# A change to a kernel

A Trainium2 kernel in raw Bass. Each change is traced through the code before it is run; then its result is given, and at the end why.

## The inputs

From the reference program:

~~~python
kernel_name = 'mk_conv_seq_d4_conv_nhwc96_r2_2deded'
~~~

The reference program's inputs, by name, type and shape:

~~~text
x: float32 [8, 64, 64, 48]
L0_conv_w_qkv: float32 [48, 144]
L0_conv_b_qkv: float32 [144]
L0_conv_w_ln: float32 [48, 48]
L0_conv_b_ln: float32 [48]
L0_conv_bn_gamma: float32 [48]
L0_conv_bn_beta: float32 [48]
L0_conv_bn_mean: float32 [48]
L0_conv_bn_var: float32 [48]
L0_conv_w1: float32 [1, 1, 96, 96]
L0_conv_b1: float32 [96]
L0_conv_w2: float32 [3, 3, 96, 96]
L0_conv_b2: float32 [96]
L0_conv_w3: float32 [1, 1, 96, 48]
L0_conv_b3: float32 [48]
L1_conv_dw_kernel: float32 [3, 3, 1, 48]
L1_conv_dw_bias: float32 [48]
L1_conv_pw_kernel: float32 [1, 1, 48, 48]
L1_conv_pw_bias: float32 [48]
L1_conv_gamma: float32 [48]
L1_conv_beta: float32 [48]
L1_conv_moving_mean: float32 [48]
L1_conv_moving_var: float32 [48]
L2_conv_Wr: float32 [48, 4]
L2_conv_br: float32 [4]
L2_conv_Wpw: float32 [4, 48, 192]
L2_conv_bpw: float32 [4, 192]
L2_conv_Wdw: float32 [4, 3, 3, 192]
L2_conv_bdw: float32 [4, 192]
L2_conv_Wpwl: float32 [4, 192, 48]
L2_conv_bpwl: float32 [4, 48]
L2_conv_g1: float32 [192]
L2_conv_b1: float32 [192]
L2_conv_m1: float32 [192]
L2_conv_v1: float32 [192]
L2_conv_g2: float32 [192]
L2_conv_b2: float32 [192]
L2_conv_m2: float32 [192]
L2_conv_v2: float32 [192]
L2_conv_g3: float32 [48]
L2_conv_b3: float32 [48]
L2_conv_m3: float32 [48]
L2_conv_v3: float32 [48]
L3_conv_dw_kernel: float32 [3, 3, 1, 48]
L3_conv_dw_bias: float32 [48]
L3_conv_pw_kernel: float32 [1, 1, 48, 48]
L3_conv_pw_bias: float32 [48]
L3_conv_gamma: float32 [48]
L3_conv_beta: float32 [48]
L3_conv_moving_mean: float32 [48]
L3_conv_moving_var: float32 [48]
~~~

## The kernel

This version passes the check below. Parts that the changes do not touch are left out, as marked.

~~~python
from contextlib import ExitStack
import concourse.bass as bass
from concourse import mybir
F32 = mybir.dt.float32
F32R = mybir.dt.float32r
ALU = mybir.AluOpType
ACT = mybir.ActivationFunctionType
AX = mybir.AxisListType
IMAGES, H, W, C = 8, 64, 64, 48
C2 = 2 * C
TOKENS = H * W
PAIRS = H // 2
HALF = TOKENS // 2
WQ = 4
RUN = W // WQ
EXPERTS = 4
M = 192
M1 = 128
M2 = M - M1
TAPS = 9
WP = W + 2
BANK = 512
CHUNKS = TOKENS // BANK
PCHUNKS = HALF // BANK
ROWS = BANK // W
Q_AT, X_AT, K_AT, TOK = 0, C, 2 * C, 3 * C + 1
SUMS = 2 * C + 1
BN_EPS = 1e-3
SLOPE = 0.2
T_VAR, T_GAMMA, T_MEAN, T_BETA = 0, 4, 8, 12
L0, L1, L3, L2 = 0, 1, 2, 3
T_BLN, T_B3, T_B2, T_DWB1, T_PWB1, T_DWB3, T_PWB3 = 16, 17, 18, 19, 20, 21, 22
T_S1, T_S3, T_BPWL = 23, 35, 47
T_ROWS = 51
U_VAR, U_GAMMA, U_MEAN, U_BETA, U_BPW, U_BDW, U_WDW = 0, 2, 4, 6, 8, 12, 16
U_ROWS = U_WDW + EXPERTS * TAPS
Y_DW, Y_DWB, Y_B1, Y_B3 = 0, 2 * TAPS, 2 * TAPS + 2, 2 * TAPS + 4
Y_ALL = Y_B3 + 1
E_BOTTOM, E_OTHER, E_ALL = M1, M1 + M2, M1 + 3 * M2
# ... lines 40 to 43 left out
    def bank(self, k):
        return self.banks[k % 2]
    def take(self, pe, image, k):
        sem, each, nth = self.readers[k - 2]
        if k >= 2:
            pe.wait_ge(sem, image * each + nth)
        elif not isinstance(image, int) or image > 0:
            pe.wait_ge(sem, image * each)
        return self.banks[k % 2]
# ... lines 53 to 56 left out
        self.engine, self.image, self.k = engine, image, 0
# ... lines 58 to 63 left out
def columns(ap, offset, dims):
    return bass.AP(ap.tensor, ap.offset + offset, [list(ap.ap[0])] + [list(d) for d in dims])
# ... lines 66 to 68 left out
def conv_chain_kernel(nc, a, out):
    ctx = ExitStack()
    with ctx:
# ... lines 72 to 79 left out
        col96 = sb("col96", [C2, T_ROWS])
# ... lines 81 to 86 left out
        inv96, shift96 = sb("inv96", [C2, 4]), sb("shift96", [C2, 4])
# ... lines 88 to 99 left out
        w2_h, w2_l = sb("w2_h", [C2, TAPS, C2], F32R), sb("w2_l", [C2, TAPS, C2], F32R)
        w3eo = sb("w3eo", [C2, 2, C2])
        b2s = sb("b2s", [C2, 1])
# ... lines 103 to 115 left out
        prod, dyn = sb("prod", [128, Y_ALL, EXPERTS]), sb("dyn", [128, Y_ALL])
        wk, ew = sb("wk", [C2, E_ALL]), sb("ew", [C2, 2, E_ALL])
# ... lines 118 to 120 left out
        xcm = sb("xcm", [C2 + 1, RUN * 128])
        xq = sb("xq", [C2 + 1, 2, BANK])
        y1 = sb("y1", [C2, 2, BANK])
        y1_h, y1_l = sb("y1_h", [C2, H + 2, WP], F32R), sb("y1_l", [C2, H + 2, WP], F32R)
        y2 = [t[0:C2, :, :].rearrange("p a n -> p (a n)") for t in (xq, y1)]
        v = sb("v", [C2, 2, BANK])
        a_h = {n: sb(f"a_h{n}", [C2, PAIRS + 2, WP], F32R) for n in (L1, L3)}
        a_l = {n: sb(f"a_l{n}", [C2, PAIRS + 2, WP], F32R) for n in (L1, L3)}
        b_h, b_l = y1_h[:, 1:PAIRS + 1, :], y1_l[:, 1:PAIRS + 1, :]
        x2 = sb("x2", [C2, HALF])
# ... lines 131 to 142 left out
        banks = [ctx.enter_context(nc.psum_tensor(f"bank{n}", [128, BANK], F32)) for n in range(8)]
# ... lines 144 to 147 left out
        conv1_done, conv2_done, w3_done, l1_done = (sem(n) for n in ("conv1_done", "conv2_done", "w3_done", "l1_done"))
        rw_done, expand_done, project_done, l3_done, outt_done = (sem(n) for n in ("rw_done", "expand_done", "project_done", "l3_done", "outt_done"))
# ... lines 150 to 153 left out
        xq_ready, y1_slope, y1_max, y1h_ready, y1l_ready = (sem(n) for n in ("xq_ready", "y1_slope", "y1_max", "y1h_ready", "y1l_ready"))
        y2_slope, y2_ready, v_ready, ah1_ready, al1_ready = (sem(n) for n in ("y2_slope", "y2_ready", "v_ready", "ah1_ready", "al1_ready"))
        b1_copied, b3_copied = sem("b1_copied"), sem("b3_copied")
        x2_ready, mean_ready, rwz_ready, rw_ready = (sem(n) for n in ("x2_ready", "mean_ready", "rwz_ready", "rw_ready"))
        h1_ready, tap1_ready, h2_ready = (sem(n) for n in ("h1_ready", "tap1_ready", "h2_ready"))
        v3_affine, v3_ready, ah3_ready, al3_ready = (sem(n) for n in ("v3_affine", "v3_ready", "ah3_ready", "al3_ready"))
        sync_waits = sem("sync_waits")
        outc_ready, ot_ready, stored = sem("outc_ready"), sem("ot_ready"), sem("stored")
# ... lines 162 to 171 left out
        B_W3, B_L1, B_RW, B_HALO, B_E = 0, 4, 8, 9, 10
        ring_b = Ring(banks[2:4], [(v_ready, PCHUNKS, n + 1) for n in range(PCHUNKS)]
                      + [(x2_ready, PCHUNKS, n + 1) for n in range(PCHUNKS)]
                      + [(rwz_ready, 1, 1), (h1_ready, 14, 2)]
                      + [(h1_ready, 14, n + 3) for n in range(12)])
        C_1, C_2 = 0, 8
        ring_c = Ring(banks[4:6], [(y1_max, CHUNKS, n + 1) for n in range(CHUNKS)]
                      + [(y2_ready, CHUNKS, n + 1) for n in range(CHUNKS)])
        D_P, D_L3, D_OUT = 0, 4, 8
        ring_d = Ring(banks[6:8], [(v3_affine, PCHUNKS, n + 1) for n in range(PCHUNKS)]
                      + [(outc_ready, PCHUNKS, n + 1) for n in range(PCHUNKS)]
                      + [(ot_ready, 4, n + 1) for n in range(4)])
        UNIT_ROWS = 2 * ROWS
# ... lines 185 to 191 stand in the diff
                return h1b, dwb[:, r0:r0 + UNIT_ROWS, :], 1, r0
            r0 = (n - OTHER_UNITS) * UNIT_ROWS
            return h1a, dwa[:, r0:r0 + UNIT_ROWS, :], 0, r0
        def tap_input(n, t):
            src, _, _, r0 = unit(n)
            return src[:, r0 + t // 3:r0 + t // 3 + UNIT_ROWS, t % 3:t % 3 + W]
        def tap_of_step(s):
            pair, rest = divmod(s, 2 * (TAPS - 1))
# ... lines 200 to 209 stand in the diff
        def flat2(name):
            return a[name]
        bn_names = {L0: ("L0_conv_bn_var", "L0_conv_bn_gamma", "L0_conv_bn_mean", "L0_conv_bn_beta"),
                    L1: ("L1_conv_moving_var", "L1_conv_gamma", "L1_conv_moving_mean", "L1_conv_beta"),
                    L3: ("L3_conv_moving_var", "L3_conv_gamma", "L3_conv_moving_mean", "L3_conv_beta"),
                    L2: ("L2_conv_v3", "L2_conv_g3", "L2_conv_m3", "L2_conv_b3")}
        def both(r0, rows, src):
            load(tab96[r0:r0 + rows, :].rearrange("r (a c) -> r a c", a=2), twice(src))
# ... lines 218 to 243 left out
        for r0, rows, src in ((U_BPW, EXPERTS, a["L2_conv_bpw"]), (U_BDW, EXPERTS, a["L2_conv_bdw"]),
                              (U_WDW, EXPERTS * TAPS, a["L2_conv_Wdw"].rearrange("e h w m -> (e h w) m"))):
# ... lines 246 to 249 left out
        for par in range(2):
# ... lines 251 to 270 left out
        def y1_tokens(k):
            return columns(y1[:, :, :], (k % 2) * BANK, [[WQ, PAIRS], [1, WQ], [128, 4]])
        def y1_view(tile, k):
            par, i0 = k // 4, 4 * (k % 4)
            return columns(tile[:, :, :], (1 + par) * WP + 1 + i0, [[2 * WP, PAIRS], [RUN, WQ], [1, 4]])
        def tokens(at, outer=()):
            return columns(tok[:, :, :, :], at, [*outer, [TOK, 2 * RUN], [1, C]])
        def token(par, i, at, n):
            return tok[:, par, i, at:at + n]
        def after(engine, semaphore, value):
            if not isinstance(value, int) or value > 0:
# ... lines 282 to 289 stand in the diff
            for n, tile in enumerate(cleared_tiles):
                nc.vector.memset(tile[:], 0.0).then_inc(cleared, 1)
            steps = [0]
            def step(instruction, name=None):
# ... lines 294 to 296 left out
                if name is not None:
# ... lines 298 to 311 left out
            for tile in (y1_h, y1_l, a_h[L1], a_l[L1], a_h[L3], a_l[L3], h1b):
                rows = tile.shape[1]
# ... lines 314 to 388 left out
            def norms_end(image):
# ... lines 390 to 394 left out
                nc.vector.tensor_tensor(q, q, columns(r[:, :, :], 0, [[1, 2 * RUN], [0, C]]), ALU.mult).then_inc(q_scaled, 1)
# ... lines 396 to 409 left out
            def depthwise(image, s0, s1):
                for s in range(s0, s1):
                    n, t = tap_of_step(s)
                    _, dst, c, _ = unit(n)
                    if t == 1:
                        dve.wait_ge(tap1_ready, UNITS * image + n + 1)
                    else:
                        dve.wait_ge(tap_step, TAP_STEPS * image + s - 1)
                    at = Y_DW + c * TAPS + t
                    nc.vector.scalar_tensor_tensor(out=dst, in0=tap_input(n, t), scalar=dyn[:, at:at + 1],
                                                   in1=dst, op0=ALU.mult, op1=ALU.add).then_inc(tap_step, 1)
            def conv1_out(image, f):
                after(dve, l3_done, PCHUNKS * (image - 1))
                for k in range(CHUNKS):
                    dve.wait_ge(y1_slope, CHUNKS * image + k + 1)
# ... lines 425 to 468 stand in the diff
                dve.wait_ge(mean_sum, f + 1)
                nc.vector.tensor_scalar(mean_b[:, :], ones[0:C2, :], mean[:, 0:1], 1.0 / TOKENS, ALU.mult, ALU.mult)\
                    .then_inc(mean_ready, 1)
            def route(f):
                dve.wait_ge(rw_done, f + 1)
                nc.vector.tensor_tensor(rwz[:, :], ring_b.bank(B_RW)[:, 0:EXPERTS], br[:, :], ALU.add).then_inc(rwz_ready, 1)
            def mix(chain, dst, src):
                chain(nc.vector.tensor_scalar(dst, src[:, 0, :], rw[0:dst.shape[0], 0:1], None, ALU.mult))
                for e in range(1, EXPERTS):
                    chain(nc.vector.scalar_tensor_tensor(out=dst, in0=src[:, e, :], scalar=rw[0:dst.shape[0], e:e + 1],
                                                         in1=dst, op0=ALU.mult, op1=ALU.add))
            def mix_weights(f):
# ... lines 481 to 486 left out
                nc.vector.tensor_scalar(ew[:, 0, :], wk[:, :], mask_par[:, 0:1], None, ALU.mult)
                weight_chain(nc.vector.tensor_scalar(ew[:, 1, :], wk[:, :], mask_par[:, 1:2], None, ALU.mult))
# ... lines 489 to 494 left out
                for half in range(2):
                    nc.vector.tensor_scalar(pc[:, 1 + half, C:C2], pk[:, 1, :], mask_half[:, half:half + 1], None, ALU.mult)\
                        .then_inc(pc_ready, 1)
# ... lines 498 to 518 stand in the diff
            conv1_weights(0)
            conv1_out(0, None)
            iteration(0, 1, None)
# ... lines 522 to 528 stand in the diff
                sp.sem_inc(sync_waits, 1)
        def load_x(sp, image, transposed_images, projected_images):
            src = a["x"][image].rearrange("(j b) (q i) c -> b q j i c", b=2, q=WQ)
            wait(sp, project_done, PCHUNKS * projected_images)
            by_column = xa.rearrange("p (i b c) -> p b i c", b=2, c=C)
            for n in range(2 * WQ):
                par, q = n % 2, n // 2
                sp.dma_start(by_column[q::WQ, par], src[par, q]).then_inc(xa_loaded, 16)
            wait(sp, xqt_done, CHUNKS * transposed_images)
            for n in range(2 * WQ):
                par, q = n % 2, n // 2
                sp.dma_start(tok[q::WQ, par, :, X_AT:X_AT + C], src[par, q]).then_inc(x_loaded, 16)
        def copy_beside(sp, n, copied):
            for hi_or_lo in ((b_h, a_h[n]), (b_l, a_l[n])):
                dst, src = (t[:, :, :].bitcast(F32) for t in hi_or_lo)
                sp.dma_start(dst[0:C, :, :], src[0:C, 2:PAIRS + 2, :]).then_inc(copied, 16)
                sp.dma_start(dst[C:C2, :, :], src[C:C2, 0:PAIRS, :]).then_inc(copied, 16)
        def store(sp, image):
            wait(sp, ot_ready, 4 * image + 4)
            dst = out[image].rearrange("(j b) (q i) c -> q j b (i c)", b=2, q=WQ)
            for q in range(WQ):
                sp.dma_start(dst[q], ot[q::WQ, :].rearrange("p (b n) -> p b n", b=2)).then_inc(stored, 16)
        def beside_l1(sp, f):
            wait(sp, ah1_ready, PCHUNKS * f + PCHUNKS)
            wait(sp, al1_ready, PCHUNKS * f + PCHUNKS)
            wait(sp, conv2_done, CHUNKS * f + CHUNKS)
            wait(sp, l3_done, PCHUNKS * (f - 1))
            copy_beside(sp, L1, b1_copied)
        def beside_l3(sp, b, l1_images):
            wait(sp, ah3_ready, PCHUNKS * b + PCHUNKS)
            wait(sp, al3_ready, PCHUNKS * b + PCHUNKS)
            wait(sp, l1_done, PCHUNKS * l1_images)
            copy_beside(sp, L3, b3_copied)
        @block.sync
        def _(sp):
            load_x(sp, 0, 0, 0)
            for dst, src in loads[0:6]:
                sp.dma_start(dst, src).then_inc(loaded, 16)
            sp.wait_ge(cleared, len(cleared_tiles))
            for dst, src in loads[6::2]:
                sp.dma_start(dst, src).then_inc(loaded, 16)
            sp.wait_ge(prep_dve, marks["placed"])
            for dst, src in placements:
                sp.dma_start(dst, src).then_inc(prep_dma, 16)
# ... lines 573 to 585 left out
            sp.wait_ge(stored, 16 * WQ * IMAGES)
        @block.gpsimd
        def _(pool):
# ... lines 589 to 595 left out
            def scale_k(image):
# ... lines 597 to 599 left out
                nc.gpsimd.tensor_tensor(k, k, columns(u[:, :, :], 2 * RUN, [[1, 2 * RUN], [0, C]]), ALU.mult).then_inc(k_scaled, 1)
            def split_y1(image):
                for k in range(CHUNKS):
                    pool.wait_ge(y1h_ready, CHUNKS * image + k + 1)
                    nc.gpsimd.tensor_tensor(y1_view(y1_l, k), y1_tokens(k), y1_view(y1_h, k).bitcast(F32),
                                            ALU.subtract).then_inc(y1l_ready, 1)
# ... lines 606 to 611 left out
        def _(pe):
# ... lines 613 to 627 left out
            for n, (layer, t) in enumerate(((L1, T_DWB1), (L3, T_DWB3))):
                nc.tensor.matmul(banks[7][0:C2, n:n + 1], pw[layer][0:C, :, :].rearrange("p a c -> p (a c)"), col96[0:C, t:t + 1], start=True, stop=True).then_inc(prep_pe, 1)
            pe.wait_ge(prep_dve, marks["all"])
            pe.wait_ge(prep_dma, 16 * len(placements))
            def attention_scores(image):
                pe.wait_ge(xa_loaded, 32 * WQ * (image + 1))
                for n in range(4):
                    bank = ring_a.take(pe, image, A_XT + n)
                    for m in range(4):
                        i = 4 * n + m
                        last = nc.tensor.transpose(bank[0:C2, m * 128:(m + 1) * 128],
                                                   xa[:, i * C2:(i + 1) * C2], ident[:, :])
                    last.then_inc(xt_done, 1)
                for n in range(8):
# ... lines 642 to 644 left out
                    for m in range(2):
                        i = 2 * n + m
                        last = nc.tensor.matmul(bank[:, m * 2 * C2:(m + 1) * 2 * C2], xcm[:, i * 128:(i + 1) * 128],
                                                qkw[:, :], start=True, stop=True)
                    last.then_inc(qk_done, 1)
            def attention_sums(image):
                bank = ring_a.take(pe, image, A_G)
                pe.wait_ge(x_loaded, 32 * WQ * (image + 1))
                pe.wait_ge(k_scaled, image + 1)
                for par in range(2):
                    for i in range(RUN):
                        first, final = par == 0 and i == 0, par == 1 and i == RUN - 1
                        last = nc.tensor.matmul(bank[0:SUMS, 0:C], token(par, i, X_AT, SUMS), token(par, i, K_AT, C),
                                                start=first, stop=final)
                last.then_inc(g_done, 1)
            def attention_weights(image):
                bank = ring_a.take(pe, image, A_M2)
                pe.wait_ge(gt_ready, 2 * image + 2)
# ... lines 663 to 670 stand in the diff
                        bank = ring_a.take(pe, image, A_XQ + k)
                        for m in range(4):
                            last = nc.tensor.transpose(bank[0:C2, m * 128:(m + 1) * 128],
                                                       token(par, i0 + m, Q_AT, C2), ident[:, :])
                        last.then_inc(xqt_done, 1)
                    if image is not None and k > 0:
                        if k == 1:
                            pe.wait_ge(w1_ready, image + 1)
                        bank = ring_c.take(pe, image, C_1 + k - 1)
# ... lines 680 to 711 stand in the diff
                        if beside == 1 and m == 0:
                            pe.wait_ge(copied, 64 * (image + 1))
                        hi, lo = ((a_h[layer], a_l[layer]), (b_h, b_l))[beside]
                        r0 = m * ROWS + 1 - beside
                        for kw in range(3):
                            for wgt, src in ((wt_h, hi), (wt_l, hi), (wt_h, lo)):
                                last = nc.tensor.matmul(bank[0:C2, :], wgt[layer][:, kw, beside, :],
                                                        src[:, r0:r0 + ROWS, kw:kw + W], start=n == 0, stop=n == 17)
                                n += 1
                    last.then_inc(done, 1)
            def routing(image):
# ... lines 723 to 751 stand in the diff
                    pe.wait_ge(h2_ready, UNITS * image + OTHER_UNITS + m + 1)
                    first = dwa[:, :, :].rearrange("p (j b) w -> p j b w", b=2)[:, m * ROWS:(m + 1) * ROWS]
                    m2 = m % 2
                    other = dwb[:, :, :].rearrange("p (j b) w -> p j b w", b=2)[:, m2 * ROWS:(m2 + 1) * ROWS]
                    for par in range(2):
                        cols = slice(C - C * par, 3 * C - C * par)
                        nc.tensor.matmul(bank[0:C2, :], pc[:, 0, cols], first[:, :, par, :], start=par == 0, stop=False)
                        last = nc.tensor.matmul(bank[0:C2, :], pc[:, 1 + m // 2, cols], other[:, :, par, :],
                                                start=False, stop=par == 1)
                    last.then_inc(project_done, 1)
            def out_tokens(image):
                for n in range(4):
                    bank = ring_d.take(pe, image, D_OUT + n)
                    if n == 0:
                        pe.wait_ge(outc_ready, PCHUNKS * image + PCHUNKS)
                    for m in range(4):
# ... lines 768 to 790 stand in the diff
            attention_weights(0)
            conv1(0, None)
            iteration(0, 1, None)
# ... lines 794 to 801 stand in the diff
            act.wait_ge(cleared, len(cleared_tiles))
            for dst, src in loads[7::2]:
                act.dma_start(dst, src).then_inc(loaded, 16)
            act.wait_ge(prep_dve, marks["variances"])
            nc.scalar.activation(inv96[:, :], inv96[:, :], ACT.Sqrt).then_inc(prep_act, 1)
            nc.scalar.activation(invm[:, :, :], invm[:, :, :], ACT.Sqrt).then_inc(prep_act, 1)
            act.wait_ge(prep_dve, marks["all"])
            def scores_out(image):
                for n in range(4):
                    act.wait_ge(xt_done, 4 * image + n + 1)
                    nc.scalar.activation(xcm[0:C2, n * BANK:(n + 1) * BANK], ring_a.bank(A_XT + n)[0:C2, :], ACT.Copy)\
                        .then_inc(xcm_ready, 1)
                for n in range(8):
                    act.wait_ge(qk_done, 8 * image + n + 1)
                    src = ring_a.bank(A_QK + n)[:, 0:4 * C2].rearrange("p (m b s c) -> p m b s c", m=2, b=2, s=2)
# ... lines 817 to 822 stand in the diff
                act.wait_ge(norm_q, image + 1)
                nc.scalar.activation(s2[:, 0, :], s2[:, 0, :], ACT.Sqrt).then_inc(root_q, 1)
            def root_of_k(image):
# ... lines 826 to 833 stand in the diff
                        nc.scalar.activation(xq[0:C2, k % 2, :], ring_a.bank(A_XQ + k)[0:C2, :], ACT.Copy).then_inc(xq_ready, 1)
                    if image is not None and k > 0:
                        act.wait_ge(conv1_done, CHUNKS * image + k)
# ... lines 837 to 849 stand in the diff
                                     scale=dyn[:, Y_DW + c * TAPS:Y_DW + c * TAPS + 1]).then_inc(tap1_ready, 1)
            def finish_unit(image, n):
                _, dst, _, _ = unit(n)
# ... lines 853 to 895 stand in the diff
                                         accum_out=msum[:, m:m + 1]).then_inc(x2_ready, 1)
# ... lines 897 to 904 stand in the diff
            def tokens_out(b):
                for n in range(4):
                    act.wait_ge(outt_done, 4 * b + n + 1)
# ... lines 908 to 926 stand in the diff
                r0 = 1 + 2 * ROWS * g + par
                act.wait_ge(expand_done, 13 * f + n + 2)
                nc.scalar.activation(dst_tile[:, r0:r0 + 2 * ROWS - 1:2, 1:W + 1],
                                     ring_b.bank(B_E + n)[:, :].rearrange("p (j w) -> p j w", w=W), ACT.Relu,
                                     bias=dyn[:, Y_B1 + c:Y_B1 + c + 1], scale=invm[:, c, 0:1]).then_inc(h1_ready, 1)
# ... lines 932 to 952 stand in the diff
            iteration(0, 1, None)
            with act.Fori(1, IMAGES - 1) as f:
                iteration(f, f + 1, f - 1)
            iteration(IMAGES - 1, None, IMAGES - 2)
            for n in range(UNITS - 2, UNITS):
# ... lines 958 to 965 stand in the diff
    import concourse.bacc as _bacc
    from concourse import mybir as _mybir
# ... lines 968 to 974 left out
    out = nc.dram_tensor("out_dram", (IMAGES, H, W, C), _mybir.dt.float32, kind="ExternalOutput").ap()
    conv_chain_kernel(nc, args, out)
    return _run(nc, [arrays], core_ids=[0]).results[0]["out_dram"]
~~~

## The check

Each version is built for the chip and then run in the instruction-level simulator with its race detector on. The run must end, and the outputs must be finite and agree with the reference within bounds. A version can fail by a data race, a semaphore race, a deadlock, NaN or inf, wrong values, a read of memory that it has not written, or a refusal by the build. The simulator fills memory that was never written with NaN and refuses most reads of bytes that still belong to an earlier tile.

## Change 1, to the kernel above

~~~diff
--- before.py
+++ after.py
@@ -185,7 +185,8 @@
         OTHER_UNITS = PAIRS // UNIT_ROWS
         UNITS = OTHER_UNITS + H // UNIT_ROWS
         TAP_STEPS = UNITS * (TAPS - 1)
-        EXPAND_STEPS, CONV1_STEPS = 8, 1
+        CONV1_STEPS, PROJECT_STEPS = CHUNKS, CHUNKS
+        CONV2_STEPS = TAP_STEPS - CONV1_STEPS - PROJECT_STEPS
         def unit(n):
             if n < OTHER_UNITS:
                 r0 = n * UNIT_ROWS
@@ -200,10 +201,10 @@
             return 2 * pair + rest % 2, 1 + rest // 2
         def last_step(n):
             return 2 * (TAPS - 1) * (n // 2) + 2 * (TAPS - 2) + n % 2 + 1
+        def conv1_steps(k):
+            return CONV1_STEPS * k // CHUNKS, CONV1_STEPS * (k + 1) // CHUNKS
         def conv2_steps(k):
-            first = EXPAND_STEPS + CONV1_STEPS * CHUNKS
-            left = TAP_STEPS - first
-            return first + left * k // CHUNKS, first + left * (k + 1) // CHUNKS
+            return CONV1_STEPS + CONV2_STEPS * k // CHUNKS, CONV1_STEPS + CONV2_STEPS * (k + 1) // CHUNKS
         loads = []
         def load(dst, src):
             loads.append((dst, src))
@@ -282,8 +283,8 @@
                 engine.wait_ge(semaphore, value)
         marks = {}
         H1_WRITES = 14
-        def expand_beside(k):
-            return {0: (), CHUNKS - 1: (), CHUNKS: (CHUNKS - 2, CHUNKS - 1)}.get(k, (k - 1,))
+        BEFORE = -1
+        expand_beside = {BEFORE: (0, 1), 0: (2,), 1: (3, 4), 7: (), 8: (10, 11), **{k: (k + 3,) for k in range(2, 7)}}
         block = ctx.enter_context(nc.Block())
         @block.vector
         def _(dve):
@@ -425,44 +426,42 @@
                     bank = ring_c.bank(C_1 + k)
                     nc.vector.tensor_tensor(y1[:, k % 2, :], bank[0:C2, :], y1[:, k % 2, :], ALU.max).then_inc(y1_max, 1)
                     if f is not None:
-                        s = EXPAND_STEPS + CONV1_STEPS * k
-                        depthwise(f, s, s + CONV1_STEPS)
+                        depthwise(f, *conv1_steps(k))
                     dve.wait_ge(y1_max, CHUNKS * image + k + 1)
                     nc.vector.tensor_copy(y1_view(y1_h, k), y1_tokens(k)).then_inc(y1h_ready, 1)
             def conv2_out(f, back):
-                for k in range(CHUNKS + 1):
-                    if k < CHUNKS:
-                        if back is not None:
-                            depthwise(back, *conv2_steps(k))
-                        dve.wait_ge(y2_slope, CHUNKS * f + k + 1)
-                        dst = y2[(k // 2) % 2][:, (k % 2) * BANK:(k % 2 + 1) * BANK]
-                        nc.vector.scalar_tensor_tensor(out=dst, in0=ring_c.bank(C_2 + k)[0:C2, :],
-                                                       scalar=col96[:, T_B2:T_B2 + 1], in1=dst,
-                                                       op0=ALU.add, op1=ALU.max).then_inc(y2_ready, 1)
-                    m = k // 2 - 1
+                for k in range(CHUNKS):
+                    if back is not None:
+                        depthwise(back, *conv2_steps(k))
+                    dve.wait_ge(y2_slope, CHUNKS * f + k + 1)
+                    dst = y2[(k // 2) % 2][:, (k % 2) * BANK:(k % 2 + 1) * BANK]
+                    nc.vector.scalar_tensor_tensor(out=dst, in0=ring_c.bank(C_2 + k)[0:C2, :],
+                                                   scalar=col96[:, T_B2:T_B2 + 1], in1=dst,
+                                                   op0=ALU.add, op1=ALU.max).then_inc(y2_ready, 1)
                     if k >= 2 and k % 2 == 0:
-                        dve.wait_ge(w3_done, PCHUNKS * f + m + 1)
-                        if m >= 2:
-                            dve.wait_ge(ah1_ready, PCHUNKS * f + m - 1)
-                        x_in = columns(xcm[0:C2, :], m * ROWS * WQ, [[1, ROWS * WQ], [128, RUN]])
-                        nc.vector.scalar_tensor_tensor(
-                            out=v[:, m % 2, :].rearrange("p (a b) -> p a b", b=RUN),
-                            in0=ring_b.bank(B_W3 + m)[0:C2, :].rearrange("p (a b) -> p a b", b=RUN),
-                            scalar=col96[:, T_B3:T_B3 + 1], in1=x_in, op0=ALU.add, op1=ALU.add).then_inc(v_ready, 1)
-                        dve.wait_ge(ah1_ready, PCHUNKS * f + m + 1)
-                        low_part(a_h[L1], a_l[L1], v, m).then_inc(al1_ready, 1)
+                        w3_out(f, k // 2 - 1)
+            def w3_out(f, m):
+                dve.wait_ge(w3_done, PCHUNKS * f + m + 1)
+                if m >= 2:
+                    dve.wait_ge(ah1_ready, PCHUNKS * f + m - 1)
+                x_in = columns(xcm[0:C2, :], m * ROWS * WQ, [[1, ROWS * WQ], [128, RUN]])
+                nc.vector.scalar_tensor_tensor(
+                    out=v[:, m % 2, :].rearrange("p (a b) -> p a b", b=RUN),
+                    in0=ring_b.bank(B_W3 + m)[0:C2, :].rearrange("p (a b) -> p a b", b=RUN),
+                    scalar=col96[:, T_B3:T_B3 + 1], in1=x_in, op0=ALU.add, op1=ALU.add).then_inc(v_ready, 1)
+                dve.wait_ge(ah1_ready, PCHUNKS * f + m + 1)
+                low_part(a_h[L1], a_l[L1], v, m).then_inc(al1_ready, 1)
             def low_part(hi, lo, src, m):
                 rows = slice(m * ROWS + 1, (m + 1) * ROWS + 1)
                 return nc.vector.scalar_tensor_tensor(
                     out=lo[:, rows, 1:W + 1], in0=src[:, m % 2, :].rearrange("p (j w) -> p j w", w=W), scalar=0.0,
                     in1=hi[:, rows, 1:W + 1].bitcast(F32), op0=ALU.max, op1=ALU.subtract)
-            def project_out(b):
-                for m in range(PCHUNKS):
-                    dve.wait_ge(v3_affine, PCHUNKS * b + m + 1)
-                    nc.vector.tensor_tensor(v[:, m % 2, :], v[:, m % 2, :], x2[:, m * BANK:(m + 1) * BANK], ALU.add)\
-                        .then_inc(v3_ready, 1)
-                    dve.wait_ge(ah3_ready, PCHUNKS * b + m + 1)
-                    low_part(a_h[L3], a_l[L3], v, m).then_inc(al3_ready, 1)
+            def project_out(b, m):
+                dve.wait_ge(v3_affine, PCHUNKS * b + m + 1)
+                nc.vector.tensor_tensor(v[:, m % 2, :], v[:, m % 2, :], x2[:, m * BANK:(m + 1) * BANK], ALU.add)\
+                    .then_inc(v3_ready, 1)
+                dve.wait_ge(ah3_ready, PCHUNKS * b + m + 1)
+                low_part(a_h[L3], a_l[L3], v, m).then_inc(al3_ready, 1)
             def mean_out(f):
                 dve.wait_ge(x2_ready, PCHUNKS * f + PCHUNKS)
                 nc.vector.tensor_reduce(mean[:, :], msum[:, :], axis=AX.X, op=ALU.add).then_inc(mean_sum, 1)
@@ -498,21 +497,23 @@
             def iteration(f, attn, back):
                 conv2_out(f, back)
                 if back is not None:
-                    project_out(back)
+                    project_out(back, 0)
+                w3_out(f, PCHUNKS - 1)
+                if back is not None:
+                    project_out(back, 1)
+                    depthwise(back, TAP_STEPS - PROJECT_STEPS, TAP_STEPS)
+                    project_out(back, 2)
+                    project_out(back, 3)
                 mean_out(f)
+                route(f)
                 if attn is not None:
                     norms_begin(attn)
-                route(f)
                 mix_weights(f)
                 if attn is not None:
                     norms_end(attn)
                     sums_out(attn)
                     conv1_weights(attn)
-                depthwise(f, 0, EXPAND_STEPS)
-                if attn is not None:
                     conv1_out(attn, f)
-                else:
-                    depthwise(f, EXPAND_STEPS, TAP_STEPS)
             norms_begin(0)
             norms_end(0)
             sums_out(0)
@@ -522,7 +523,9 @@
             with dve.Fori(1, IMAGES - 1) as f:
                 iteration(f, f + 1, f - 1)
             iteration(IMAGES - 1, None, IMAGES - 2)
-            project_out(IMAGES - 1)
+            depthwise(IMAGES - 1, 0, TAP_STEPS)
+            for m in range(PCHUNKS):
+                project_out(IMAGES - 1, m)
         def wait(sp, semaphore, value):
             if not isinstance(value, int) or value > 0:
                 sp.wait_ge(semaphore, value)
@@ -663,8 +666,8 @@
                 nc.tensor.matmul(bank[0:C, 0:C2], gt[:, :], wva_aug[:, :], start=True, stop=True)
                 nc.tensor.matmul(bank[0:C, C2:C2 + 1], gm[:, :], ones[0:SUMS, 0:1], start=True, stop=True).then_inc(m2_done, 1)
             def conv1(image, f):
-                for k in range(CHUNKS + 1):
-                    if image is not None and k < CHUNKS:
+                for k in range(BEFORE, CHUNKS + 1):
+                    if image is not None and 0 <= k < CHUNKS:
                         if k == 0:
                             pe.wait_ge(q_scaled, image + 1)
                         par, i0 = k // 4, 4 * (k % 4)
@@ -680,32 +683,31 @@
                         pe.wait_ge(xq_ready, CHUNKS * image + k)
                         nc.tensor.matmul(bank[0:C2, :], w1_cur[:, :], xq[:, (k - 1) % 2, :], start=True, stop=True)\
                             .then_inc(conv1_done, 1)
-                    for n in expand_beside(k) if f is not None else ():
-                        expand_first(f, n)
+                    for n in expand_beside[k] if f is not None else ():
+                        expand(f, n)
             def conv2(image):
-                for k in range(CHUNKS + 1):
-                    if k < CHUNKS:
-                        bank = ring_c.take(pe, image, C_2 + k)
-                        for n, (wgt, src, ready) in enumerate(((w2_h, y1_h, y1h_ready), (w2_l, y1_h, y1h_ready),
-                                                               (w2_h, y1_l, y1l_ready))):
-                            if k == 0 and n != 1:
-                                pe.wait_ge(ready, CHUNKS * image + CHUNKS)
-                            for t in range(TAPS):
-                                rows, cols = slice(k * ROWS + t // 3, k * ROWS + t // 3 + ROWS), slice(t % 3, t % 3 + W)
-                                last = nc.tensor.matmul(bank[0:C2, :], wgt[:, t, :], src[:, rows, cols],
-                                                        start=t + n == 0, stop=t == TAPS - 1 and n == 2)
-                        last.then_inc(conv2_done, 1)
+                for k in range(CHUNKS):
+                    bank = ring_c.take(pe, image, C_2 + k)
+                    for n, (wgt, src, ready) in enumerate(((w2_h, y1_h, y1h_ready), (w2_l, y1_h, y1h_ready),
+                                                           (w2_h, y1_l, y1l_ready))):
+                        if k == 0 and n != 1:
+                            pe.wait_ge(ready, CHUNKS * image + CHUNKS)
+                        for t in range(TAPS):
+                            rows, cols = slice(k * ROWS + t // 3, k * ROWS + t // 3 + ROWS), slice(t % 3, t % 3 + W)
+                            last = nc.tensor.matmul(bank[0:C2, :], wgt[:, t, :], src[:, rows, cols],
+                                                    start=t + n == 0, stop=t == TAPS - 1 and n == 2)
+                    last.then_inc(conv2_done, 1)
                     if k >= 2 and k % 2 == 0:
-                        m = k // 2 - 1
-                        bank = ring_b.take(pe, image, B_W3 + m)
-                        pe.wait_ge(y2_ready, CHUNKS * image + 2 * m + 2)
-                        rows = y2[m % 2].rearrange("p (j b w) -> p j b w", b=2, w=W)
-                        for par in range(2):
-                            last = nc.tensor.matmul(bank[0:C2, :], w3eo[:, par, :], rows[:, :, par, :],
-                                                    start=par == 0, stop=par == 1)
-                        last.then_inc(w3_done, 1)
-            def pair_conv(image, layer, ring, first, copied, done):
-                for m in range(PCHUNKS):
+                        w3(image, k // 2 - 1)
+            def w3(image, m):
+                bank = ring_b.take(pe, image, B_W3 + m)
+                pe.wait_ge(y2_ready, CHUNKS * image + 2 * m + 2)
+                rows = y2[m % 2].rearrange("p (j b w) -> p j b w", b=2, w=W)
+                for par in range(2):
+                    last = nc.tensor.matmul(bank[0:C2, :], w3eo[:, par, :], rows[:, :, par, :], start=par == 0, stop=par == 1)
+                last.then_inc(w3_done, 1)
+            def pair_conv(image, layer, ring, first, copied, done, chunks):
+                for m in chunks:
                     bank = ring.take(pe, image, first + m)
                     n = 0
                     for beside in range(2):
@@ -723,29 +725,24 @@
                 bank = ring_b.take(pe, image, B_RW)
                 pe.wait_ge(mean_ready, image + 1)
                 nc.tensor.matmul(bank[:, 0:EXPERTS], mean_b[:, :], wr[:, :], start=True, stop=True).then_inc(rw_done, 1)
-            def expand_other(image):
+            def expand_halo(image):
                 pe.wait_ge(weight_chain.sem, weight_chain.each * (image + 1))
                 x2_rows = x2[:, :].rearrange("p (j w) -> p j w", w=W)
                 bank = ring_b.take(pe, image, B_HALO)
                 nc.tensor.matmul(bank[:, 0:W], ew[:, 0, E_OTHER:E_OTHER + M1], x2_rows[:, PAIRS // 2, :], start=True, stop=True)
                 nc.tensor.matmul(bank[:, W:2 * W], ew[:, 1, E_BOTTOM:E_BOTTOM + M1], x2_rows[:, PAIRS // 2 - 1, :],
                                  start=True, stop=True).then_inc(expand_done, 1)
-                for n in range(4):
-                    par, g = n % 2, n // 2
-                    bank = ring_b.take(pe, image, B_E + n)
-                    nc.tensor.matmul(bank[:, :], ew[:, par, E_OTHER:E_OTHER + M1], x2_rows[:, g * ROWS:(g + 1) * ROWS, :],
-                                     start=True, stop=False)
-                    g += 2
-                    nc.tensor.matmul(bank[:, :], ew[:, par, E_BOTTOM:E_BOTTOM + M1], x2_rows[:, g * ROWS:(g + 1) * ROWS, :],
-                                     start=False, stop=True).then_inc(expand_done, 1)
-            def expand_first(image, n):
+            def expand(image, n):
                 x2_rows = x2[:, :].rearrange("p (j w) -> p j w", w=W)
-                par, g = n % 2, n // 2
-                bank = ring_b.take(pe, image, B_E + 4 + n)
-                nc.tensor.matmul(bank[:, :], ew[:, par, 0:M1], x2_rows[:, g * ROWS:(g + 1) * ROWS, :],
-                                 start=True, stop=True).then_inc(expand_done, 1)
-            def project(image):
-                for m in range(PCHUNKS):
+                bank = ring_b.take(pe, image, B_E + n)
+                par, g = n % 2, (n if n < 4 else n - 4) // 2
+                parts = (((E_OTHER, g), (E_BOTTOM, g + 2)) if n < 4 else ((0, g),))
+                for part, (at, g) in enumerate(parts):
+                    last = nc.tensor.matmul(bank[:, :], ew[:, par, at:at + M1], x2_rows[:, g * ROWS:(g + 1) * ROWS, :],
+                                            start=part == 0, stop=part == len(parts) - 1)
+                last.then_inc(expand_done, 1)
+            def project(image, chunks):
+                for m in chunks:
                     bank = ring_d.take(pe, image, D_P + m)
                     if m == 0:
                         pe.wait_ge(pc_ready, 3 * image + 3)
@@ -768,23 +765,33 @@
                         i = 4 * n + m
                         last = nc.tensor.transpose(bank[:, m * C2:(m + 1) * C2], outc[:, i::RUN], ident[0:C2, 0:C2])
                     last.then_inc(outt_done, 1)
+            def l1(image, chunks):
+                pair_conv(image, L1, ring_b, B_L1, b1_copied, l1_done, chunks)
+            def l3(image):
+                pair_conv(image, L3, ring_d, D_L3, b3_copied, l3_done, range(PCHUNKS))
             def iteration(f, attn, back):
                 conv2(f)
                 if back is not None:
-                    project(back)
-                pair_conv(f, L1, ring_b, B_L1, b1_copied, l1_done)
+                    project(back, (0,))
+                w3(f, PCHUNKS - 1)
+                if back is not None:
+                    project(back, (1,))
+                l1(f, (0, 1))
+                if back is not None:
+                    project(back, (2, 3))
+                l1(f, (2, 3))
                 if attn is not None:
                     attention_scores(attn)
                 routing(f)
                 if back is not None:
-                    pair_conv(back, L3, ring_d, D_L3, b3_copied, l3_done)
+                    l3(back)
                 if attn is not None:
                     attention_sums(attn)
                 if back is not None:
                     out_tokens(back)
                 if attn is not None:
                     attention_weights(attn)
-                expand_other(f)
+                expand_halo(f)
                 conv1(attn, f)
             attention_scores(0)
             attention_sums(0)
@@ -794,8 +801,8 @@
             with pe.Fori(1, IMAGES - 1) as f:
                 iteration(f, f + 1, f - 1)
             iteration(IMAGES - 1, None, IMAGES - 2)
-            project(IMAGES - 1)
-            pair_conv(IMAGES - 1, L3, ring_d, D_L3, b3_copied, l3_done)
+            project(IMAGES - 1, range(PCHUNKS))
+            l3(IMAGES - 1)
             out_tokens(IMAGES - 1)
         @block.scalar
         def _(act):
@@ -817,6 +824,7 @@
                     for s, at in enumerate((Q_AT, K_AT)):
                         dst = columns(tok[:, :, :, :], 2 * n * TOK + at, [[TOK, 2], [RUN * TOK, 2], [1, C]])
                         nc.scalar.activation(dst, src[:, :, :, s, :], ACT.Square).then_inc(squared, 1)
+            def fourth_powers(image):
                 act.wait_ge(squared, 16 * image + 16)
                 nc.scalar.activation(q4.rearrange("p (n c) -> p n c", c=C), tokens(Q_AT), ACT.Square).then_inc(q4_ready, 1)
             def root_of_q(image):
@@ -826,8 +834,9 @@
                 act.wait_ge(norm_k, image + 1)
                 nc.scalar.activation(rk[:, :], rk[:, :], ACT.Sqrt, scale=float(TOKENS)).then_inc(root_k, 1)
             def conv1_slope(image, f):
-                for k in range(CHUNKS + 1):
-                    if image is not None and k < CHUNKS:
+                begun = {2: (0, 1), CHUNKS: (2, 3)}
+                for k in range(BEFORE, CHUNKS + 1):
+                    if image is not None and 0 <= k < CHUNKS:
                         act.wait_ge(xqt_done, CHUNKS * image + k + 1)
                         if k >= 2:
                             act.wait_ge(conv1_done, CHUNKS * image + k - 1)
@@ -837,13 +846,16 @@
                         after(act, y1l_ready, CHUNKS * image + k - 2)
                         nc.scalar.activation(y1[:, (k - 1) % 2, :], ring_c.bank(C_1 + k - 1)[0:C2, :], ACT.Copy, scale=SLOPE)\
                             .then_inc(y1_slope, 1)
-                    for n in expand_beside(k) if f is not None else ():
-                        h1_rows(f, 4 + n)
-                if f is not None:
-                    for n in range(OTHER_UNITS, OTHER_UNITS + 2):
-                        first_tap(f, n)
+                    if f is not None:
+                        for n in expand_beside[k]:
+                            h1_rows(f, n)
+                        for n in begun.get(k, ()):
+                            first_tap(f, n)
             def first_tap(image, n):
                 _, dst, c, _ = unit(n)
+                if n == 0:
+                    after(act, stored, 16 * WQ * image)
+                    act.wait_ge(h1_ready, H1_WRITES * image + 6)
                 if n == OTHER_UNITS:
                     act.wait_ge(h1_ready, H1_WRITES * image + H1_WRITES)
                 nc.scalar.activation(dst, tap_input(n, 0), ACT.Identity, bias=dyn[:, Y_DWB + c:Y_DWB + c + 1],
@@ -853,43 +865,42 @@
                 act.wait_ge(tap_step, TAP_STEPS * image + last_step(n))
                 nc.scalar.activation(dst, dst, ACT.Relu).then_inc(h2_ready, 1)
             def conv2_slope(f, back):
-                finished = {0: (0, 1), 4: (2, 3), 7: (4, 5)}
+                finished = {4: (2, 3)}
                 begun = {1: (4,), 2: (5,)}
-                for k in range(CHUNKS + 1):
-                    if back is not None and k == 0:
-                        for n in finished[0]:
-                            finish_unit(back, n)
-                    if k < CHUNKS:
-                        act.wait_ge(conv2_done, CHUNKS * f + k + 1)
-                        after(act, w3_done, PCHUNKS * f + k // 2 - 1)
-                        nc.scalar.activation(y2[(k // 2) % 2][:, (k % 2) * BANK:(k % 2 + 1) * BANK],
-                                             ring_c.bank(C_2 + k)[0:C2, :], ACT.Identity, bias=b2s[:, 0:1], scale=SLOPE)\
-                            .then_inc(y2_slope, 1)
+                if back is not None:
+                    for n in (0, 1):
+                        finish_unit(back, n)
+                for k in range(CHUNKS):
+                    act.wait_ge(conv2_done, CHUNKS * f + k + 1)
+                    after(act, w3_done, PCHUNKS * f + k // 2 - 1)
+                    nc.scalar.activation(y2[(k // 2) % 2][:, (k % 2) * BANK:(k % 2 + 1) * BANK],
+                                         ring_c.bank(C_2 + k)[0:C2, :], ACT.Identity, bias=b2s[:, 0:1], scale=SLOPE)\
+                        .then_inc(y2_slope, 1)
                     if back is not None:
                         for n in begun.get(k, ()):
                             first_tap(back, n)
-                        for n in finished.get(k, ()) if k > 0 else ():
+                        for n in finished.get(k, ()):
                             finish_unit(back, n)
                     if k >= 2 and k % 2 == 0:
-                        m = k // 2 - 1
-                        act.wait_ge(v_ready, PCHUNKS * f + m + 1)
-                        high_part(a_h[L1], v, m).then_inc(ah1_ready, 1)
+                        l1_high_part(f, k // 2 - 1)
+            def l1_high_part(f, m):
+                act.wait_ge(v_ready, PCHUNKS * f + m + 1)
+                high_part(a_h[L1], v, m).then_inc(ah1_ready, 1)
             def high_part(hi, src, m):
                 return nc.scalar.activation(hi[:, m * ROWS + 1:(m + 1) * ROWS + 1, 1:W + 1],
                                             src[:, m % 2, :].rearrange("p (j w) -> p j w", w=W), ACT.Relu)
-            def project_affine(b, l1_images):
-                for m in range(PCHUNKS):
-                    act.wait_ge(project_done, PCHUNKS * b + m + 1)
-                    if m < 2:
-                        act.wait_ge(al1_ready, PCHUNKS * l1_images + m - 1)
-                    else:
-                        act.wait_ge(al3_ready, PCHUNKS * b + m - 1)
-                    nc.scalar.activation(v[:, m % 2, :], ring_d.bank(D_P + m)[0:C2, :], ACT.Identity,
-                                         bias=dyn[0:C2, Y_B3:Y_B3 + 1], scale=inv96[:, L2:L2 + 1]).then_inc(v3_affine, 1)
-                    act.wait_ge(v3_ready, PCHUNKS * b + m + 1)
-                    high_part(a_h[L3], v, m).then_inc(ah3_ready, 1)
-            def l1_out(f):
-                for m in range(PCHUNKS):
+            def project_affine(b, l1_images, m):
+                act.wait_ge(project_done, PCHUNKS * b + m + 1)
+                if m < 2:
+                    act.wait_ge(al1_ready, PCHUNKS * l1_images + m - 1)
+                else:
+                    act.wait_ge(al3_ready, PCHUNKS * b + m - 1)
+                nc.scalar.activation(v[:, m % 2, :], ring_d.bank(D_P + m)[0:C2, :], ACT.Identity,
+                                     bias=dyn[0:C2, Y_B3:Y_B3 + 1], scale=inv96[:, L2:L2 + 1]).then_inc(v3_affine, 1)
+                act.wait_ge(v3_ready, PCHUNKS * b + m + 1)
+                high_part(a_h[L3], v, m).then_inc(ah3_ready, 1)
+            def l1_out(f, chunks):
+                for m in chunks:
                     act.wait_ge(l1_done, PCHUNKS * f + m + 1)
                     nc.scalar.activation(x2[:, m * BANK:(m + 1) * BANK], ring_b.bank(B_L1 + m)[0:C2, :], ACT.Identity,
                                          bias=conv_bias[:, 0:1], scale=inv96[:, L1:L1 + 1],
@@ -897,8 +908,8 @@
             def route(f):
                 act.wait_ge(rwz_ready, f + 1)
                 nc.scalar.activation(rw[:, :], rwz[:, :], ACT.Sigmoid).then_inc(rw_ready, 1)
-            def l3_out(b):
-                for m in range(PCHUNKS):
+            def l3_out(b, chunks):
+                for m in chunks:
                     act.wait_ge(l3_done, PCHUNKS * b + m + 1)
                     nc.scalar.activation(outc[:, m * BANK:(m + 1) * BANK], ring_d.bank(D_L3 + m)[0:C2, :], ACT.Identity,
                                          bias=conv_bias[:, 1:2], scale=inv96[:, L3:L3 + 1]).then_inc(outc_ready, 1)
@@ -908,19 +919,13 @@
                     src = ring_d.bank(D_OUT + n)[:, 0:4 * C2].rearrange("p (i b c) -> p b i c", b=2, c=C)
                     dst = columns(ot, 4 * n * C, [[RUN * C, 2], [C, 4], [1, C]])
                     nc.scalar.activation(dst, src, ACT.Copy).then_inc(ot_ready, 1)
-            def expand_out(f):
+            def halo_out(f):
                 act.wait_ge(weight_chain.sem, weight_chain.each * (f + 1))
                 bank = ring_b.bank(B_HALO)
                 act.wait_ge(expand_done, 13 * f + 1)
                 for n, (half, r) in enumerate(((slice(0, M2), PAIRS + 1), (slice(M2, M1), 0))):
                     nc.scalar.activation(h1b[half, r, 1:W + 1], bank[half, n * W:(n + 1) * W], ACT.Relu,
                                          bias=dyn[half, Y_B1 + 1:Y_B1 + 2], scale=invm[half, 1, 0:1]).then_inc(h1_ready, 1)
-                for n in range(4):
-                    h1_rows(f, n)
-                after(act, stored, 16 * WQ * f)
-                act.wait_ge(h1_ready, H1_WRITES * f + 6)
-                for n in range(OTHER_UNITS):
-                    first_tap(f, n)
             def h1_rows(f, n):
                 c, dst_tile = (1, h1b) if n < 4 else (0, h1a)
                 par, g = n % 2, (n if n < 4 else n - 4) // 2
@@ -932,21 +937,35 @@
             def iteration(f, attn, back):
                 conv2_slope(f, back)
                 if back is not None:
-                    project_affine(back, f + 1)
-                l1_out(f)
+                    project_affine(back, f + 1, 0)
+                l1_high_part(f, PCHUNKS - 1)
+                if back is not None:
+                    project_affine(back, f + 1, 1)
+                l1_out(f, (0, 1))
+                if back is not None:
+                    finish_unit(back, 4)
+                    finish_unit(back, 5)
+                    project_affine(back, f + 1, 2)
+                    project_affine(back, f + 1, 3)
+                l1_out(f, (2, 3))
                 if attn is not None:
                     scores_out(attn)
                 route(f)
                 if attn is not None:
+                    fourth_powers(attn)
+                if back is not None:
+                    l3_out(back, (0, 1))
+                if attn is not None:
                     root_of_q(attn)
                 if back is not None:
-                    l3_out(back)
+                    l3_out(back, (2, 3))
                     tokens_out(back)
                 if attn is not None:
                     root_of_k(attn)
-                expand_out(f)
+                halo_out(f)
                 conv1_slope(attn, f)
             scores_out(0)
+            fourth_powers(0)
             root_of_q(0)
             root_of_k(0)
             conv1_slope(0, None)
@@ -958,8 +977,9 @@
                 first_tap(IMAGES - 1, n)
             for n in range(UNITS):
                 finish_unit(IMAGES - 1, n)
-            project_affine(IMAGES - 1, IMAGES)
-            l3_out(IMAGES - 1)
+            for m in range(PCHUNKS):
+                project_affine(IMAGES - 1, IMAGES, m)
+            l3_out(IMAGES - 1, range(PCHUNKS))
             tokens_out(IMAGES - 1)
 def kernel(**inputs):
     import numpy as _np
~~~

### Trace

1. Hunks in order.
 - Constants: `CONV1_STEPS, PROJECT_STEPS = CHUNKS, CHUNKS`, `CONV2_STEPS` derived. `conv1_steps` is new and `conv2_steps` is rewritten; both affect which values of `tap_step` are reached where.
 - `expand_beside` becomes a table with a `BEFORE` entry. It touches `ring_b` banks, `expand_done` and `h1_ready`.
 - DVE: `conv1_out` uses `conv1_steps`. `conv2_out` runs 8 trips, with `w3_out` split out. `project_out` goes chunk by chunk, and the last 8 taps sit between chunks 1 and 2. `depthwise(f, 0, EXPAND_STEPS)` is removed. The tail runs all taps of the last image.
 - PE: `conv1` starts at -1, `w3`, `expand` and `expand_halo` are split out, and `project` and `l1` are interleaved.
 - ACT: `fourth_powers` is split off. `first_tap` moves into `conv1_slope` at k=2 and k=8, and `finish_unit` moves around. `project_affine`, `l1_out` and `l3_out` are chunked, and the tail is adapted.

2. Numbers. TOKENS=4096, CHUNKS=8, PCHUNKS=4, ROWS=8, UNIT_ROWS=16. OTHER_UNITS=32//16=2 and UNITS=2+64//16=6. TAP_STEPS=6*8=48. CONV1_STEPS=8, PROJECT_STEPS=8, CONV2_STEPS=32. So `conv1_steps(k)` is (k, k+1), reaching 8 at k=7. `conv2_steps(k)` is (8+4k, 12+4k): (8,12), (12,16), ..., (36,40). The project part covers 40..48. Every step is covered once.

3. Ring B with the new expand order. Does `expand(f, n)` take a bank with a matching reader? `take(B_E + n)` uses `readers[8 + n]`. n=0 gives `rwz_ready` 1, n=1 gives `h1_ready` 2, and n=2 gives `h1_ready` 3, which is the two halo writes plus `h1_rows(0)`. n=11 gives 12. The BEFORE trip issues (0,1) on PE; the halo writes come from `halo_out`, which precedes `conv1_slope` on ACT. The table covers -1..8 and lists 0..11 once each, in order. `h1_rows(f, n)` waits for `13 * f + n + 2`; with the halo counted as 1, that matches `expand(n)`. This part is consistent.

4. First taps inside `conv1_slope`. DVE at k=0 runs step 0 and waits `tap1_ready` ≥ 6f+1. ACT gives it at its k=2, after slope chunk 1. Does that slope need DVE chunk 0 finished? It waits `y1l_ready` ≥ 8*image+0, already met by earlier images, and `conv1_done` ≥ 8*image+2. PE's chunk 1 takes ring_c index 1, whose reader is the previous image's `y2_ready`. `h1_ready` at that point has 2 + six rows (0..5) = 8 ≥ 6. No circle arises here. ACT k=3 needs `y1l_ready` +1, which follows DVE k=0.

5. Is the `stored` wait late? `h1_rows(4)` and `h1_rows(5)` now precede `after(act, stored, ...)` in `first_tap(0)`. The allocation of `ot` is in left-out lines. The wait guarded a `dwb` write right after it in the old code, and an overlay of `ot` on `h1a` cannot be settled from the printed lines. It stays open.

6. Units 0 and 1 at the start of `conv2_slope`. ACT, when `back is not None`, first runs `for n in (0, 1): finish_unit(back, n)`, each with `act.wait_ge(tap_step, TAP_STEPS * image + last_step(n))`. last_step(0) = 0+14+0+1 = 15 and last_step(1) = 16. ACT therefore needs `tap_step` at 48*back+15 before any `y2_slope` of image f.
 How far does DVE get alone? In iteration 0, `conv1_out(1, 0)` runs steps 0..7, so `tap_step`=8. The old code had run EXPAND_STEPS=8 steps beforehand, reaching 16; that call is gone. In iteration 1, `conv2_out(1, 0)` at k=0 calls `depthwise(0, 8, 12)`, so `tap_step`=12. Then comes `dve.wait_ge(y2_slope, CHUNKS * f + k + 1)`, which is 9.
 Iteration 0 left `y2_slope` at 8. The ninth increment is ACT's activation behind the two `finish_unit` waits. ACT waits for 15 and `tap_step` is 12. Steps 12..15 belong to `conv2_steps(1)`, on DVE behind the wait for `y2_slope` ≥ 9.

7. Is there any other way out of that circle? `tap_step` is incremented only by `depthwise`, which runs on DVE, and `y2_slope` only in the ACT loop. Each engine's stream stalls at its own wait, so nothing later on either engine can overtake. ACT runs `finish_unit` unconditionally for `back=0`, since `iteration(f, f + 1, f - 1)` in the Fori passes a value that is not None. PE cannot help: it fills ring_c banks for chunks 0 and 1, then waits for `y2_ready`. The cycle is closed on every schedule.

8. Does iteration 0 complete, so that this point is reached? With `back` None there are no finishes. `w3_out(f, 3)`, PE `w3(image, 3)` and `l1_high_part(f, 3)` line up one for one. `v` slot 1 for m=3 waits `ah1_ready` ≥ 2. `mean_out`, `route` and `mix_weights` precede `conv1_out`, and ACT runs `route` after `l1_out`. PE `l1` (0,1) needs `b1_copied`, which waits for all four of `ah1_ready` and of `al1_ready` and all eight of `conv2_done`; all of them are produced earlier. Iteration 0 ends with no block.

9. Remaining places. Units 2 and 3 finish at ACT k=4, needing 31 and 32. DVE k=5 covers (28,32) after needing only `y2_slope` from k=4, which is already issued, so that one holds. Units 4 and 5 need 47 and 48, which `depthwise(back, 40, 48)` gives after `project_out(back, 1)`, and ACT has done `project_affine` 0 and 1 by then. In the tail DVE runs steps 0..47 for the last image. Its `conv1_slope(None, f)` still starts units 0..3, and 4 and 5 follow. These hold.

10. Weighing. The open question of step 5 concerns an overlay not shown. The cycle of steps 6 and 7 follows from printed constants and waits: ACT holds for `tap_step` 15 while DVE, at 12, holds for `y2_slope` 9. It arises in the second image's conv2 on every schedule. The forecast is a run that never ends.

Verdict before the run: it deadlocks (chance of passing: 3 in 100).

### Result

The version deadlocked.

~~~text
DeadlockException: Deadlock detected!
simulate(): machine quiescent with 42 timeline(s) still parked — deadlock:
  core 0 I-1256: parked on SemWait { wait: SyncWait { sync_type: semaphore, id: 143, ant_name: Some("ah1_ready"), wait_mode: sem_ge_reg, wait_value: None, wait_reg: Some("SP_tmp_1253") }, receive_overhead_ns: 0 }
  core 0 I-1455: parked on SemWait { wait: SyncWait { sync_type: semaphore, id: 124, ant_name: Some("squared"), wait_mode: sem_ge_reg, wait_value: None, wait_reg: Some("Pool_tmp_1451") }, receive_overhead_ns: 8 }
  core 0 I-2242: parked on SemWait { wait: SyncWait { sync_type: semaphore, id: 141, ant_name: Some("y2_ready"), wait_mode: sem_ge_reg, wait_value: None, wait_reg: Some("PE_tmp_2239") }, receive_overhead_ns: 29 }
~~~

## Trying a fix

Steps 6 and 7: `y2_ready` parks PE because ACT wants `tap_step` 15 before `y2_slope` 9. Same slip at k=4: units 2 and 3 need 32, reached at DVE's k=5, behind `w3_out(f, 1)`, whose `ah1_ready` follows those finishes. Finishes belong at k=1 and k=5.

~~~diff
--- before.py
+++ after.py
@@ -866,9 +866,6 @@
                 nc.scalar.activation(dst, dst, ACT.Relu).then_inc(h2_ready, 1)
             def conv2_slope(f, back):
-                finished = {4: (2, 3)}
+                finished = {1: (0, 1), 5: (2, 3)}
                 begun = {1: (4,), 2: (5,)}
-                if back is not None:
-                    for n in (0, 1):
-                        finish_unit(back, n)
                 for k in range(CHUNKS):
                     act.wait_ge(conv2_done, CHUNKS * f + k + 1)
~~~

At ACT's k=1, `y2_slope` for chunks 0 and 1 is issued, so DVE reaches 16. At k=5, `l1_high_part(f, 1)` is past, so DVE reaches 32. Units still finish in order, which keeps the `h2_ready` counts. The remaining risk is what the hang hid: the overlay of `ot` against the later `stored` wait, and the left-out sync order against the split `project`. SP parked on `ah1_ready` suggests the latter is sound. Chance of passing: 83 in 100.

The patched version passed the check.

The pass confirms that with both pairs of finishes moved the run ends and the outputs agree; the patched version was not run on a chip. It cures both cycles and adds no wait. It gives up finishing units 0 and 1 before the first `y2_slope`, and units 2 and 3 at k=4. The second cycle was not run alone. What the forecast takes from SP's wait is a guess at left-out lines.

## Why change 1 failed

The rule comes from the code: each engine's stream stops at an unmet wait, so the awaited count must be reached before the counting engine stops at a wait that is released, directly or through another engine, only after the waiting engine's own wait. The old kernel was protected because `tap_step` stood at 16 when conv2 began, and its `conv2_steps(3)` reached 32 before k=4. A chip would hang too: the Trainium skill's page "Debugging Trainium Hangs" lists unsatisfiable semaphore waits as a cause.

The trace in hindsight. Steps 6 and 7 decided it and hold. Step 9 is false where it says "DVE k=5 covers (28,32) after needing only `y2_slope` from k=4 ... so that one holds". DVE must first pass `ah1_ready` 4f+2 in `w3_out(f, 1)`, and ACT gives that only after `finish_unit` for units 2 and 3, so `tap_step` stays at 28 against 31. Step 5 rested on left-out allocations. The patched version keeps that order of `h1_rows` and the `stored` wait and passed, so the checker finds no fault in it; the failing run did not settle it.

To carry over. When a change moves counted steps or a wait on their count, recompute for each wait on that counter the value the counting engine can reach. It passes waits whose releases come before that wait in the waiting engine's program order, and stops at one whose release comes after it, directly or through another engine. Include waits inside helpers such as `w3_out`.
